# A change to a kernel

A Trainium2 kernel in raw Bass. Each change is traced through the code before it is run; then its result is given, and at the end why.

## The inputs

From the reference program:

~~~python
kernel_name = 'mk_sandwich_d1_jaxref_r4_4a7449'
_drawn_inputs = setup_inputs
def setup_inputs(seed: int=0):
    np.random.seed(seed)
    _w = jnp.asarray
    def _L0_attn_setup():
        import jax, jax.numpy as jnp
        import numpy as np
        import math
        HIDDEN = 512
        NUM_HEADS = 16
        HEAD_SIZE = HIDDEN // NUM_HEADS
        BATCH = 2
        SEQ = 512
        key = jax.random.key(seed)
        k_x, k_wq, k_bq, k_wo, k_bo = jax.random.split(key, 5)
        scale_in = 1.0 / math.sqrt(HIDDEN)
        return {'x': jax.random.normal(k_x, (BATCH, SEQ, HIDDEN), dtype=jnp.float32), 'Wqkv': jax.random.normal(k_wq, (HIDDEN, 3 * HIDDEN), dtype=jnp.float32) * scale_in, 'bqkv': jax.random.normal(k_bq, (3 * HIDDEN,), dtype=jnp.float32) * 0.01, 'Wo': jax.random.normal(k_wo, (HIDDEN, HIDDEN), dtype=jnp.float32) * scale_in, 'bo': jax.random.normal(k_bo, (HIDDEN,), dtype=jnp.float32) * 0.01}
    _L0_attn_in = _L0_attn_setup()
    def _L0_ffn_setup():
        import jax, jax.numpy as jnp
        import numpy as np
        ZERO_POINT = 128.0
        def _dequant(wq, scale):
            return (wq.astype(jnp.float32) - ZERO_POINT) * scale[:, None]
        key = jax.random.key(seed)
        ks = jax.random.split(key, 7)
        H, I = (512, 2048)
        B, S = (2, 512)
        hidden_state = jax.random.normal(ks[0], (B, S, H), dtype=jnp.float32)
        gate_w = jax.random.randint(ks[1], (I, H), 0, 64, dtype=jnp.int32)
        up_w = jax.random.randint(ks[2], (I, H), 0, 64, dtype=jnp.int32)
        down_w = jax.random.randint(ks[3], (H, I), 0, 64, dtype=jnp.int32)
        gate_scale = jax.random.uniform(ks[4], (I,), dtype=jnp.float32) * 0.02
        up_scale = jax.random.uniform(ks[5], (I,), dtype=jnp.float32) * 0.02
        down_scale = jax.random.uniform(ks[6], (H,), dtype=jnp.float32) * 0.02
        return {'hidden_state': hidden_state, 'gate_w': gate_w, 'gate_scale': gate_scale, 'up_w': up_w, 'up_scale': up_scale, 'down_w': down_w, 'down_scale': down_scale}
    _L0_ffn_in = _L0_ffn_setup()
    _d = {'L0_attn_x': _L0_attn_in['x'], 'L0_attn_Wqkv': _L0_attn_in['Wqkv'], 'L0_attn_bqkv': _L0_attn_in['bqkv'], 'L0_attn_Wo': _L0_attn_in['Wo'], 'L0_attn_bo': _L0_attn_in['bo'], 'L0_ffn_gate_w': _L0_ffn_in['gate_w'], 'L0_ffn_gate_scale': _L0_ffn_in['gate_scale'], 'L0_ffn_up_w': _L0_ffn_in['up_w'], 'L0_ffn_up_scale': _L0_ffn_in['up_scale'], 'L0_ffn_down_w': _L0_ffn_in['down_w'], 'L0_ffn_down_scale': _L0_ffn_in['down_scale']}
    _x0 = _d['L0_attn_x']
    _d['L0_attn_x'] = jax.random.normal(jax.random.fold_in(jax.random.key(seed), 1), (4, 1024, 512), dtype=_x0.dtype)
    del _x0
    return _d
def setup_inputs(seed=0):
    import zlib
    import numpy as np
    out = dict(_drawn_inputs(seed))
    spreads = {}
    factors = {}
    for name, (base, spread) in spreads.items():
        noise = np.random.default_rng([zlib.crc32(name.encode()), seed]).standard_normal(out[name].shape)
        drawn = base * np.exp(spread * noise) if base else spread * noise
        out[name] = jnp.asarray(drawn.astype(out[name].dtype))
    for name, factor in factors.items():
        out[name] = (out[name] * factor).astype(out[name].dtype)
    return out
~~~

## The kernel

This version passes the check below.

~~~python
from contextlib import ExitStack
import concourse.bass as bass
from concourse import mybir
from concourse.alu_op_type import AluOpType as ALU
F32 = mybir.dt.float32
F32R = mybir.dt.float32r
F16 = mybir.dt.float16
BF16 = mybir.dt.bfloat16
I32 = mybir.dt.int32
ACT = mybir.ActivationFunctionType
AX = mybir.AxisListType
B, S, D = 4, 1024, 512
NH, HD = 16, 32
I = 2048
EPS = 1e-5
NG = 4 * B
XS = 1024.0
T = 4096.0
MROW = 32768.0
class Tok:
    def __init__(self, eng, value=None):
        self.eng, self.value, self.used = eng, value, False
class Queues:
    def __init__(self, nc, ctx):
        self.nc = nc
        self.q = {e: [] for e in ("pe", "act", "dve", "pool", "sp")}
        self.sem = {e: ctx.enter_context(nc.semaphore("s_" + e)) for e in ("pe", "act", "dve", "pool")}
        self.ctx = ctx
        self.n = {}
    def op(self, eng, fn, *waits):
        t = Tok(eng)
        for w in waits:
            if w is not None:
                w.used = True
        self.q[eng].append((fn, [w for w in waits if w is not None], t))
        return t
    def stream(self, name):
        self.sem[name] = self.ctx.enter_context(self.nc.semaphore(name))
        self.n[name] = 0
        return name
    def dma(self, stream, out, in_, *waits):
        self.n[stream] += 16
        t = Tok(stream, self.n[stream])
        s = self.sem[stream]
        self.q["sp"].append((lambda e: e.dma_start(out, in_).then_inc(s, 16), [w for w in waits if w is not None], None))
        for w in waits:
            if w is not None:
                w.used = True
        return t
    def count(self):
        for e in ("pe", "act", "dve", "pool"):
            v = 0
            for _, _, t in self.q[e]:
                if t.used:
                    v += 1
                t.value = v
    def run(self, eng, e):
        seen = {}
        for fn, waits, t in self.q[eng]:
            need = {}
            for w in waits:
                need[w.eng] = max(need.get(w.eng, 0), w.value)
            for s, v in need.items():
                if seen.get(s, 0) < v:
                    e.wait_ge(self.sem[s], v)
                    seen[s] = v
            ins = fn(e)
            if t is not None and t.used:
                ins.then_inc(self.sem[eng], 1)
class Ring:
    def __init__(self, bufs):
        self.bufs, self.last, self.i = bufs, [()] * len(bufs), 0
    def take(self):
        k = self.i % len(self.bufs)
        self.i += 1
        return k, self.bufs[k], self.last[k]
    def free(self, k, *toks):
        self.last[k] = toks
def build(nc, x, wqkv, bqk, bqkv, wo, bo, wg, wu, gs, us, wd, ds, out):
    ctx = ExitStack()
    with ctx:
        Q = Queues(nc, ctx)
        op, dma = Q.op, Q.dma
        base = (nc.sbuf_base + 63) // 64 * 64
        end = nc.sbuf_usable_end
        class Map:
            def __init__(self, at):
                self.at = at
            def __call__(self, name, shape, dt):
                n = 4 if dt in (F32, F32R, I32) else 2
                for s in shape[1:]:
                    n *= s
                t = nc.alloc_sbuf_tensor_at(name, shape, dt, offset=self.at)
                self.at += (n + 31) // 32 * 32
                assert self.at <= end, (name, self.at, end)
                return t
        fence = ctx.enter_context(nc.sbuf_tensor("fence", [128, (end - base) // 4 - 32], F32))
        A = Map(base)
        a0 = A.at
        W = [A(f"w{p}", [128, 4, 1536], F16) for p in "hl"]
        xT = [A(f"xT{p}", [128, 4, S], F16) for p in "hl"]
        stage0 = A("stage0", [128, 2, 2, S], F16)
        V0 = A("v0", [128, 8, 512], F32)
        a1 = A.at
        V = [V0, A("v1", [128, 8, 512], F32)]
        a2 = A.at
        packs = [[A(f"{c}pack{i}", [128, 4, S], F16) for c in "qk"] for i in range(2)]
        Pt = A("pt", [128, 2, 4, 512], F32)
        stage1 = A("stage1", [128, 2, 2, S], F16)
        tq = A("tq", [128, 2, 512], F32)
        a3 = A.at
        WO = [A(f"wo{p}", [128, 4, 512], F16) for p in "hl"]
        atT = [A(f"at{p}", [128, 4, S], F16) for p in "hl"]
        atf = A("atf", [128, 512], F32)
        rec = A("rec", [128, 512], F32)
        xin = A("xin", [128, 2, 512], F32)
        xn = A("xn", [128, 2, 512], F32)
        xr = A("xr", [128, 2, 512], F32)
        yt = A("yt", [128, 512], F32)
        x1 = A("x1", [128, 2, 512], F32)
        x2s = A("x2s", [128, 2, 2, 4, 128], F16)
        bo_b = A("bo_b", [128, 512], F32)
        bv_b = A("bv_b", [128, 512], F32)
        ident = A("ident", [128, 128], F32)
        id16 = A("id16", [128, 128], F16)
        low = A("low", [128, 128], F16)
        ones = A("ones", [128, 32], F32)
        onesb = A("onesb", [128, 128], BF16)
        mcol = A("mcol", [128, 2, 48], F32)
        mt = A("mt", [32, 128], F32)
        mt16 = A("mt16", [32, 2, 128], F16)
        bcol = A("bcol", [128, 8], F32)
        abcol = A("abcol", [128, 8], F32)
        nrm = A("nrm", [128, 64], F32)
        half = A("half", [128, 8], F32)
        st = A("st", [128, 3, 6], F32)
        mv = A("mv", [128, 6, 2], F32)
        rs = A("rs", [128, 6, 2], F32)
        gsc = A("gsc", [128, 16], F32)
        usc = A("usc", [128, 16], F32)
        raw = A("raw", [128, 2, 1024], I32)
        Bm = Map(a0)
        GU = Bm("gu", [128, 4, 2, I], F16)
        WD = Bm("wd", [128, 16, 512], F32R)
        assert Bm.at <= a1
        R0 = Map(a2)
        wraw = R0("wraw", [128, 3, 4, 512], F32)
        woraw = R0("woraw", [128, 4, 512], F32)
        braw = R0("braw", [128, 1536], F32)
        R1 = Map(a1)
        sq = R1("sq", [128, 4, 2048], BF16)
        Bm = Map(a1)
        x2in = Bm("x2in", [128, 2, 4, 2, 4, 128], F16)
        x1in = Bm("x1in", [128, 2, 4, 512], F32)
        sg = Bm("sg", [128, 2, 512], F32)
        hf = Bm("hf", [128, 2, 512], F32)
        hh = Bm("hh", [128, 4, 512], F32R)
        hl = Bm("hl", [128, 4, 512], F32R)
        ds_b = Bm("ds_b", [128, 512], F32)
        yy = Bm("yy", [128, 4, 512], F32)
        assert Bm.at <= a3, (Bm.at, a3)
        ps = ctx.enter_context(nc.psum_tensor("ps", [128, 8, 512], F32))
        x1d = nc.dram_tensor("x1d", (B * S, D), F32, kind="Internal").ap()
        x2d = nc.dram_tensor("x2d", (B * S // 128, 128, 1024), F16, kind="Internal").ap()
        xf = x.rearrange("b s d -> (b s) d")
        of = out.rearrange("b s d -> (b s) d")
        banks = Ring([ps[:, i, :] for i in range(6)])
        sbanks = banks
        NUM, DEN = ps[:, 6, :], ps[:, 7, :]
        s_w = [Q.stream(f"d_w{i}") for i in range(6)]
        s_raw = [Q.stream(f"d_raw{i}") for i in range(2)]
        s_x = [Q.stream(f"d_x{i}") for i in range(2)]
        s_xr = [Q.stream(f"d_xr{i}") for i in range(2)]
        s_p = [Q.stream(f"d_p{i}") for i in range(2)]
        s_m = [Q.stream(f"d_m{i}") for i in range(2)]
        s_o1 = [Q.stream(f"d_o1{i}") for i in range(2)]
        s_o2 = [Q.stream(f"d_o2{i}") for i in range(2)]
        s_i = [Q.stream(f"d_i{i}") for i in range(2)]
        s_out = [Q.stream(f"d_out{i}") for i in range(4)]
        s_st = {}
        c0 = op("pool", lambda e: e.memset(ident[:], 0.0))
        t_id = op("pool", lambda e: e.affine_select(out=ident[:], in_=ident[:], compare_op=ALU.not_equal, fill=1.0,
                                                    base=0, pattern=[[-1, 128]], channel_multiplier=1), c0)
        c1 = op("pool", lambda e: e.memset(id16[:], 0.0))
        t_i16 = op("pool", lambda e: e.affine_select(out=id16[:], in_=id16[:], compare_op=ALU.not_equal, fill=MROW,
                                                     base=0, pattern=[[-1, 128]], channel_multiplier=1), c1)
        c2 = op("pool", lambda e: e.memset(low[:], 0.0))
        t_low = op("pool", lambda e: e.affine_select(out=low[:], in_=low[:], compare_op=ALU.is_ge, fill=-65504.0,
                                                     base=0, pattern=[[1, 128]], channel_multiplier=-1), c2)
        t_ones = op("pool", lambda e: e.memset(ones[:], 1.0))
        t_onesb = op("pool", lambda e: e.memset(onesb[:], 1.0))
        op("pool", lambda e: e.memset(half[:, 0:6], -0.5))
        t_half = op("pool", lambda e: e.memset(half[:, 6:8], 0.5))
        xload = {}
        def load_x(t):
            k = t % 2
            xload[t] = dma(s_x[k], xin[:, k, :], xf[t * 128:(t + 1) * 128, :], *xin_free[k])
        xin_free = [(), ()]
        load_x(0)
        load_x(1)
        wv = wqkv.rearrange("(c p) n -> p c n", p=128)
        d_w = [dma(s_w[0], wraw[:, 0, :, :], wv[:, :, 0:512])]
        dma(s_w[4], braw[:], bqkv.partition_broadcast(128))
        d_b0 = dma(s_w[4], bcol[:], bqk)
        st_free = [None] * 3
        mv_i = [0]
        def layernorm_stats(src, slot, scale, *waits):
            m = mv_i[0] % 6
            mv_i[0] += 1
            a = op("dve", lambda e: e.bn_stats(st[:, slot, :], src), *waits)
            b = op("dve", lambda e: e.bn_aggr(mv[:, m, :], st[:, slot, :]), a)
            c = op("pool", lambda e: e.tensor_scalar(rs[:, m, 0:1], mv[:, m, 1:2], EPS, scale ** -2, ALU.add, ALU.mult), b)
            d = op("pool", lambda e: e.tensor_tensor(rs[:, m, 1:2], rs[:, m, 0:1], half[:, 0:1], ALU.pow), c, t_half)
            return m, d
        t_W = {}
        lastread = [None]
        xT_w = {}
        xT_r = []
        xn_free = [(), ()]
        ln = {}
        xn_i = [0]
        def ln1_stats(t):
            ln[t] = layernorm_stats(xin[:, t % 2, :], 0, XS, xload[t])
        def normed(src, stat, *waits):
            m, r = stat
            k = xn_i[0] % 2
            xn_i[0] += 1
            return k, op("dve", lambda e: e.tensor_scalar(xn[:, k, :], src, mv[:, m, 0:1], rs[:, m, 1:2],
                                                          ALU.subtract, ALU.mult), r, *xn_free[k], *waits)
        def turned(k, a):
            kb, bk, fr = banks.take()
            for c in range(4):
                mm = op("pe", lambda e, c=c: e.transpose(bk[:, c * 128:(c + 1) * 128], xn[:, k, c * 128:(c + 1) * 128],
                                                        ident[:]), a, t_id, *fr)
            xn_free[k] = (mm,)
            return kb, bk.rearrange("p (c n) -> p c n", c=4), mm
        def ln1_norm(t):
            k, a = normed(xin[:, t % 2, :], ln[t])
            xin_free[t % 2] = (a,)
            if t + 2 < 32:
                load_x(t + 2)
            ln[t] = k, a
        def ln1_turn(t):
            col = (t % 8) * 128
            kb, src, mm = turned(*ln[t])
            h = op("act", lambda e: e.activation(xT[0][:, :, col:col + 128], src, ACT.Copy), mm, *xT_r)
            l = op("dve", lambda e: e.tensor_tensor(xT[1][:, :, col:col + 128], src, xT[0][:, :, col:col + 128],
                                                    ALU.subtract), h)
            banks.free(kb, l)
            xT_w[t] = l
        def staged(stages, items):
            n = len(stages)
            def at(i):
                for s in reversed(range(n)):
                    if 0 <= i - s < len(items):
                        stages[s](items[i - s])
            return [lambda i=i: at(i) for i in range(len(items) + n - 1)]
        LN1 = (ln1_stats, ln1_norm, ln1_turn)
        first_ln = staged(LN1, list(range(8)))
        first_ln[0]()
        first_ln[1]()
        d_w.append(dma(s_w[1], wraw[:, 1, :, :], wv[:, :, 512:1024]))
        first_ln[2]()
        first_ln[3]()
        d_w.append(dma(s_w[2], wraw[:, 2, :, :], wv[:, :, 1024:1536]))
        N_ = lambda a, b: nrm[:, a:b]
        rawof = lambda m: wraw[:, m, :, :] if m < 3 else woraw[:]
        t_b2 = op("act", lambda e: e.activation(braw[:], braw[:], ACT.Square), d_b0)
        t_bm = op("dve", lambda e: e.tensor_reduce(N_(4, 7), braw[:].rearrange("p (m n) -> p m n", m=3), AX.X, ALU.max),
                  t_b2)
        t_om = {}
        t_inv = {}
        def column_norms(m):
            t_sq = op("act", lambda e: e.activation(sq[:, :, m * 512:(m + 1) * 512], rawof(m), ACT.Square), d_w[m])
            k, bk, fr = banks.take()
            for c in range(4):
                mm = op("pe", lambda e, c=c: e.matmul(bk, onesb[:], sq[:, c, m * 512:(m + 1) * 512],
                                                      start=c == 0, stop=c == 3), t_sq, t_onesb, *fr)
            mx = op("dve", lambda e: e.reduce_max(N_(m, m + 1), bk, AX.X), mm)
            banks.free(k, mx)
            p1 = op("pool", lambda e: e.tensor_scalar(N_(8 + m, 9 + m), N_(m, m + 1), 1e-30, 2.0 ** -26,
                                                      ALU.max, ALU.mult), mx)
            t_om[m] = op("pool", lambda e: e.tensor_tensor(N_(12 + m, 13 + m), N_(8 + m, 9 + m), half[:, 0:1], ALU.pow),
                         p1, t_half)
            t_inv[m] = op("dve", lambda e: e.reciprocal(N_(28 + m, 29 + m), N_(12 + m, 13 + m)), t_om[m])
            if m == 3:
                return
            p3 = op("pool", lambda e: e.tensor_scalar(N_(22 + m, 23 + m), N_(m, m + 1), float(D), None, ALU.mult), mx)
            p4 = op("pool", lambda e: e.tensor_tensor(N_(16 + m, 17 + m), N_(22 + m, 23 + m), N_(4 + m, 5 + m),
                                                      ALU.add), p3, t_bm)
            sc_, lo_ = (2.0 / T ** 2, 2.0 ** -16) if m < 2 else (2.0 / 2.0 ** 26, 1e-30)
            p5 = op("pool", lambda e: e.tensor_scalar(N_(25 + m, 26 + m), N_(16 + m, 17 + m), sc_, lo_,
                                                      ALU.mult, ALU.max), p4)
            p7 = op("pool", lambda e: e.tensor_tensor(N_(19 + m, 20 + m), N_(25 + m, 26 + m), half[:, 0:1], ALU.pow), p5)
            t_al[m] = p7
            t_ial[m] = op("dve", lambda e: e.reciprocal(N_(40 + m, 41 + m), N_(19 + m, 20 + m)), p7)
        t_al = {}
        t_ial = {}
        t_q = {}
        def qk_scale(m):
            op("dve", lambda e: e.scalar_tensor_tensor(out=N_(32 + m, 33 + m), in0=N_(28 + m, 29 + m), scalar=1.0 / XS,
                                                       in1=N_(19 + m, 20 + m), op0=ALU.mult, op1=ALU.mult),
               t_inv[m], t_al[m])
            t_q[m] = op("dve", lambda e: e.tensor_scalar(abcol[:, 4 * m:4 * m + 4], bcol[:, 4 * m:4 * m + 4],
                                                         N_(19 + m, 20 + m), None, ALU.mult), d_b0, t_al[m])
        def vo_scale():
            op("dve", lambda e: e.scalar_tensor_tensor(out=N_(36, 37), in0=N_(40, 41), scalar=float(HD) ** -0.5,
                                                       in1=N_(41, 42), op0=ALU.mult, op1=ALU.mult), t_ial[0], t_ial[1])
            op("dve", lambda e: e.tensor_scalar(N_(34, 35), N_(30, 31), 1.0 / XS, None, ALU.mult), t_inv[2])
            return op("dve", lambda e: e.tensor_tensor(N_(35, 36), N_(31, 32), N_(42, 43), ALU.mult), t_inv[3], t_ial[2])
        c_v, c_o, esc, beta = N_(34, 35), N_(35, 36), N_(36, 37), N_(21, 22)
        def split(m):
            src = rawof(m)
            dst = [w[:, :, m * 512:(m + 1) * 512] if m < 3 else w[:] for w in (W if m < 3 else WO)]
            om = N_(12 + m, 13 + m)
            for c in range(4):
                a = op("act", lambda e, c=c: e.activation(dst[0][:, c, :], src[:, c, :], ACT.Copy, scale=om), t_om[m])
                t_W[m] = op("dve", lambda e, c=c: e.scalar_tensor_tensor(out=dst[1][:, c, :], in0=src[:, c, :], scalar=om,
                                                                        in1=dst[0][:, c, :], op0=ALU.mult,
                                                                        op1=ALU.subtract), a)
            return t_W[m]
        column_norms(0)
        first_ln[4]()
        d_w.append(dma(s_w[3], woraw[:], wo.rearrange("(c p) n -> p c n", p=128)))
        column_norms(1)
        first_ln[5]()
        dma(s_w[5], bo_b[:], bo.partition_broadcast(128))
        dma(s_w[5], gsc[:], gs)
        dma(s_w[5], usc[:], us)
        d_b = dma(s_w[5], bv_b[:], bqkv[1024:1536].partition_broadcast(128))
        qk_scale(0)
        split(0)
        first_ln[6]()
        first_ln[7]()
        qk_scale(1)
        split(1)
        first_ln[8]()
        first_ln[9]()
        column_norms(2)
        split(2)
        TERMS = ((0, 0), (1, 0), (0, 1))
        stage_free = [(), ()]
        stages = [stage0, stage1]
        st_w = {}
        tq_free = [(), ()]
        tq_i = [0]
        def qk(n, m, j):
            b, g = divmod(n, 4)
            kb, bk, fr = banks.take()
            f = m * 512 + g * 128
            for i, (a, w) in enumerate(TERMS):
                for c in range(4):
                    mm = op("pe", lambda e, a=a, w=w, c=c, i=i: e.matmul(
                        bk, W[w][:, c, f:f + 128], xT[a][:, c, j * 512:(j + 1) * 512],
                        start=i == 0 and c == 0, stop=i == 2 and c == 3), t_W[m], xT_w[b * 8 + j * 4 + 3], *fr)
            s = tq_i[0] % 2
            tq_i[0] += 1
            stage = stages[n % 2]
            hi = stage[:, m, 0, j * 512:(j + 1) * 512]
            h = op("act", lambda e: e.activation(hi, bk, ACT.Identity, scale=N_(32 + m, 33 + m),
                                                 bias=abcol[:, 4 * m + g:4 * m + g + 1]), mm, t_q[m], *stage_free[n % 2])
            t = op("act", lambda e: e.activation(tq[:, s, :], bk, ACT.Identity, scale=N_(32 + m, 33 + m),
                                                 bias=abcol[:, 4 * m + g:4 * m + g + 1]), mm, *tq_free[s])
            banks.free(kb, t)
            l = op("pool", lambda e: e.tensor_tensor(stage[:, m, 1, j * 512:(j + 1) * 512], tq[:, s, :], hi,
                                                     ALU.subtract), h, t)
            tq_free[s] = (l,)
            st_w[(n, m, j)] = h, l
            xT_r[:] = [mm]
            lastread[0] = mm
        pack_w = {}
        def load_packs(n, *free):
            i = n % 2
            stage = stages[i]
            for m, r, p in ((0, 0, 0), (0, 1, 0), (1, 0, 0), (1, 2, 0), (0, 2, 1), (1, 1, 1)):
                for h in range(4):
                    t = dma(s_p[i], packs[i][m][32 * r:32 * r + 32, h, :], stage[32 * h:32 * h + 32, m, p, :],
                            st_w[(n, m, 1)][p], st_w[(n, m, 0)][p], *free)
            pack_w[n] = t
            stage_free[n % 2] = (t,)
        v_w = {}
        v_free = [(), ()]
        def vproj(t):
            b, tt = divmod(t, 8)
            kb, bk, fr = banks.take()
            for i, (a, w) in enumerate(TERMS):
                for c in range(4):
                    mm = op("pe", lambda e, a=a, w=w, c=c, i=i: e.matmul(
                        bk, xT[a][:, c, tt * 128:(tt + 1) * 128], W[w][:, c, 1024:1536],
                        start=i == 0 and c == 0, stop=i == 2 and c == 3), t_W[2], xT_w[t], *fr)
            v = op("dve", lambda e: e.scalar_tensor_tensor(out=V[b % 2][:, tt, :], in0=bk, scalar=c_v, in1=bv_b[:],
                                                           op0=ALU.mult, op1=ALU.add), mm, t_c, *v_free[b % 2])
            banks.free(kb, v)
            v_w[t] = v
            lastread[0] = mm
        mc_free = [(), ()]
        m_tok = {}
        m_w = {}
        NB = [(0, 0), (0, 1)]
        def mjobs(n):
            lots = []
            for first in (0, 512):
                lots.append([(h, first // 128, first, 128) for h in range(4)])
                for h in (0, 2):
                    lots.append([(h, first // 128 + 1, first, 256), (h + 1, first // 128 + 1, first, 256)])
                for h in range(4):
                    lots.append([(h, first // 128 + 2, first, 384)])
                    lots.append([(h, first // 128 + 3, first, 512)])
            for h in range(4):
                for qb in range(4, 8):
                    lots.append([(h, qb, 0, 512)])
            return [lambda lot=lot: mjob(n, lot) for lot in lots]
        def mjob(n, lot):
            i = n % 2
            qp, kp = packs[i]
            kb, bk, fr = banks.take()
            at = 0
            for h, qb, k0, w in lot:
                diag = k0 + w == (qb + 1) * 128
                mm = op("pe", lambda e, h=h, qb=qb, k0=k0, w=w, at=at, diag=diag: e.matmul(
                    bk[:, at:at + w], qp[0:96, h, qb * 128:(qb + 1) * 128], kp[0:96, h, k0:k0 + w],
                    start=True, stop=not diag), pack_w[n], *fr)
                if diag:
                    mm = op("pe", lambda e, w=w, at=at: e.matmul(
                        bk[:, at + w - 128:at + w], low[:], id16[:], start=False, stop=True), t_low, t_i16)
                at += w
            h0, qb, k0, w = lot[0]
            nh = len(lot)
            col = h0 * 8 + qb if k0 == 0 else 32 + h0 * 4 + qb - 4
            step = 8 if k0 == 0 else 4
            o = mcol[:, i, col:col + step * (nh - 1) + 1:step]
            r = op("dve", lambda e: e.tensor_reduce(o, bk[:, 0:nh * w].rearrange("p (h k) -> p h k", h=nh), AX.X,
                                                    ALU.max), mm, *mc_free[i])
            banks.free(kb, r)
            m_tok[n] = r
        mt_free = [()]
        def mjoin(n):
            i = n % 2
            a = mcol[:, i, 0:32].rearrange("p (h q) -> p h q", h=4)[:, :, 4:8]
            m_tok[n] = op("dve", lambda e: e.tensor_tensor(a, a, mcol[:, i, 32:48].rearrange("p (h q) -> p h q", h=4),
                                                           ALU.max), m_tok[n])
        def mturn(n):
            i = n % 2
            c = m_tok[n]
            kb, bk, fr = banks.take()
            t = op("pe", lambda e: e.transpose(bk[0:32, 0:128], mcol[:, i, 0:32], ident[:]), c, *fr)
            mc_free[i] = (t,)
            f = op("dve", lambda e: e.tensor_scalar(mt[:], bk[0:32, 0:128], -1.0 / MROW, None, ALU.mult), t, *mt_free[0])
            banks.free(kb, f)
            g = op("dve", lambda e: e.tensor_copy(mt16[:, 0, :], mt[:]), f)
            l = op("dve", lambda e: e.tensor_tensor(mt16[:, 1, :], mt[:], mt16[:, 0, :], ALU.subtract), g)
            for p in range(2):
                d = dma(s_m[i], packs[i][0][96 + p:97 + p, :, :].rearrange("o h (q t) -> o (h q) t", q=8),
                        mt16[:, p, :], g, l)
            mt_free[0] = (d,)
            m_w[n] = d
        P = Ring([Pt[:, s, :, :] for s in range(2)])
        last_s = {}
        nd_free = [(), ()]
        at_w = {}
        at_free = [(), ()]
        def scores(n, j, kb, between):
            qp, kp = packs[n % 2]
            off = max(0, kb - 4 * j) * 128
            ks, pt, frp = P.take()
            ex = []
            for h in range(4):
                kk, bk, fr = sbanks.take()
                mm = op("pe", lambda e, h=h, bk=bk: e.matmul(
                    bk[:, off:512], kp[0:98, h, kb * 128:(kb + 1) * 128], qp[0:98, h, j * 512 + off:(j + 1) * 512],
                    start=True, stop=True), m_w[n], pack_w[n], t_k1[n % 2], *fr)
                x = op("act", lambda e, h=h, bk=bk: e.activation(pt[:, h, off:512], bk[:, off:512], ACT.Exp, scale=esc),
                       mm, t_c, *frp)
                sbanks.free(kk, x)
                ex.append(x)
                if h == 3 and kb >= 4 * j:
                    x = op("pool", lambda e: e.affine_select(
                        out=pt[:, :, off:off + 128], in_=pt[:, :, off:off + 128], compare_op=ALU.is_ge, fill=0.0,
                        base=0, pattern=[[0, 4], [1, 128]], channel_multiplier=-1), x)
                    ex = [x] * 4
                for jb in between[h]:
                    jb()
            last_s[n] = mm
            return n, j, kb, off, ks, pt, ex
        def weigh(step, between=()):
            n, j, kb, off, ks, pt, ex = step
            b, g = divmod(n, 4)
            first, last = kb == 0, kb == 4 * j + 3
            fr, frd = nd_free if first else ((), ())
            for h in range(4):
                v = V[b % 2][:, kb, g * 128 + 32 * h:g * 128 + 32 * h + 32]
                op("pe", lambda e, h=h, v=v: e.matmul(NUM[32 * h:32 * h + 32, off:512], v, pt[:, h, off:512],
                                                      start=first, stop=last), ex[h], v_w[b * 8 + kb], *fr)
            for jb in between:
                jb()
            for h in range(4):
                mm = op("pe", lambda e, h=h: e.matmul(DEN[32 * h:32 * h + 32, off:512], ones[:], pt[:, h, off:512],
                                                      start=first, stop=last), t_ones, *frd)
            P.free(ks, mm)
            if not last:
                return
            dn = op("act", lambda e: e.activation(rec[:], DEN, ACT.Copy), mm, *atf_free[0])
            nm = op("dve", lambda e: e.tensor_scalar(atf[:], NUM, beta, None, ALU.mult), mm, *atf_free[0])
            nd_free[0] = (nm,)
            nd_free[1] = (dn,)
            late_jobs.extend([lambda c=c: invert(c, dn) for c in range(4)])
            late_jobs.append(lambda: normalise(n, j, mm, nm))
            if n == NG - 1 and j == 1:
                while late_jobs:
                    late_jobs.pop(0)()
        late_jobs = []
        def invert(c, dn):
            late_w[0] = op("dve", lambda e: e.reciprocal(rec[:, c * 128:c * 128 + 128], rec[:, c * 128:c * 128 + 128]), dn)
        late_w = [None]
        def normalise(n, j, mm, nm):
            b, g = divmod(n, 4)
            cols = slice(j * 512, (j + 1) * 512)
            a = op("dve", lambda e: e.tensor_tensor(atf[:], atf[:], rec[:], ALU.mult), nm, late_w[0])
            h_ = op("pool", lambda e: e.tensor_copy(atT[0][:, g, cols], atf[:]), a, *at_free[j])
            l_ = op("pool", lambda e: e.tensor_tensor(atT[1][:, g, cols], atf[:], atT[0][:, g, cols], ALU.subtract), h_)
            atf_free[0] = (l_,)
            at_w[(b, j)] = l_
            if g == 3 and j == 1:
                v_free[b % 2] = (mm,)
        atf_free = [()]
        xr_w = {}
        xr_free = [(), ()]
        x1_free = [(), ()]
        x2_free = [(), ()]
        store = {}
        def load_xr(t):
            k = t % 2
            xr_w[t] = dma(s_xr[k], xr[:, k, :], xf[t * 128:(t + 1) * 128, :], *xr_free[k])
        def woproj(t):
            b, tt = divmod(t, 8)
            k = t % 2
            kb, bk, fr = banks.take()
            for i, (a, w) in enumerate(TERMS):
                for c in range(4):
                    mm = op("pe", lambda e, a=a, w=w, c=c, i=i: e.matmul(
                        bk, atT[a][:, c, tt * 128:(tt + 1) * 128], WO[w][:, c, :],
                        start=i == 0 and c == 0, stop=i == 2 and c == 3), t_W[3], at_w[(b, tt // 4)], *fr)
            if tt % 4 == 3:
                at_free[tt // 4] = (mm,)
            y = op("dve", lambda e: e.scalar_tensor_tensor(out=yt[:], in0=bk, scalar=c_o, in1=bo_b[:], op0=ALU.mult,
                                                           op1=ALU.add), mm, t_c)
            banks.free(kb, y)
            st1[t] = layernorm_stats(yt[:], 1, 1.0, y)
        st1 = {}
        def residual(t):
            k = t % 2
            m, r = st1[t]
            z = op("dve", lambda e: e.tensor_scalar(x1[:, k, :], yt[:], mv[:, m, 0:1], rs[:, m, 1:2], ALU.subtract,
                                                    ALU.mult), r, *x1_free[k])
            a = op("dve", lambda e: e.tensor_tensor(x1[:, k, :], x1[:, k, :], xr[:, k, :], ALU.add), z, xr_w[t])
            xr_free[k] = (a,)
            if t % 8 < 6:
                load_xr(t + 2)
            store[t, 1] = dma(s_o1[k], x1d[t * 128:(t + 1) * 128, :], x1[:, k, :], a)
            xr2[t] = layernorm_stats(x1[:, k, :], 2, XS, a)
        xr2 = {}
        def norm2(t):
            kx, a = normed(x1[:, t % 2, :], xr2[t])
            x1_free[t % 2] = (a, store[t, 1])
            xr2[t] = kx, a
        def turn2(t):
            k = t % 2
            kb, src, mm = turned(*xr2[t])
            h = op("act", lambda e: e.activation(x2s[:, k, 0, :, :], src, ACT.Copy), mm, *x2_free[k])
            l = op("dve", lambda e: e.tensor_tensor(x2s[:, k, 1, :, :], src, x2s[:, k, 0, :, :], ALU.subtract), h)
            banks.free(kb, l)
            store[t, 2] = dma(s_o2[k], x2d[t], x2s[:, k, :, :, :].rearrange("p a c n -> p (a c n)"), h, l)
            x2_free[k] = (store[t, 2],)
        WOJ = (woproj, residual, norm2, turn2)
        raw_i = [0]
        raw_free = [(), ()]
        t_gu = {}
        t_wd = [None]
        def load_ffn(which, c, free):
            k = raw_i[0] % 2
            raw_i[0] += 1
            if which < 4:
                m, half_ = divmod(which, 2)
                src = (wg, wu)[m][c * 128:(c + 1) * 128, half_ * 1024:(half_ + 1) * 1024]
                dst = GU[:, c, m, half_ * 1024:(half_ + 1) * 1024]
                ra = raw[:, k, :]
            else:
                src = wd.rearrange("(c p) n -> p c n", p=128)[:, 2 * c:2 * c + 2, :]
                dst = WD[:, 2 * c:2 * c + 2, :]
                ra = raw[:, k, :].rearrange("p (c n) -> p c n", c=2)
            d = dma(s_raw[k], ra, src, *raw_free[k])
            t = op("pool" if which % 2 else "dve",
                   lambda e: e.tensor_scalar(dst, ra, -128.0, 1.0, ALU.add, ALU.mult), d, *free)
            raw_free[k] = (t,)
            if which < 4:
                t_gu[which, c] = t
            else:
                t_wd.append(t)
        for m, j in ((0, 0), (0, 1), (1, 0), (1, 1)):
            qk(0, m, j)
        column_norms(3)
        t_c = vo_scale()
        t_k1 = [op("dve", lambda e: e.memset(packs[0][1][96:98, :, :], MROW), t_W[1])]
        load_packs(0, t_W[0], t_W[1])
        split(3)
        t_k1.append(op("dve", lambda e: e.memset(packs[1][1][96:98, :, :], MROW), t_W[3]))
        for t in range(4):
            vproj(t)
        fill = [lambda m=m, j=j: qk(1, m, j) for m in range(2) for j in range(2)]
        fill += [lambda t=t: vproj(t) for t in range(4, 8)]
        for i, job in enumerate(mjobs(0)):
            job()
            if i % 4 == 2 and fill:
                fill.pop(0)()
        mjoin(0)
        mturn(0)
        for job in fill:
            job()
        load_packs(1, t_W[2], t_W[3])
        def spread(jobs, slots):
            out_ = {s: [] for s in range(12)}
            for i, jb in enumerate(jobs):
                out_[slots[i * len(slots) // len(jobs)]].append(jb)
            return out_
        pend = None
        for n in range(NG):
            b, g = divmod(n, 4)
            plans = []
            if g == 0 and b > 0:
                plans.append(spread(staged(WOJ, list(range(8 * b - 8, 8 * b))), [0, 1, 2, 3, 6, 7, 8, 9, 9, 10, 11]))
            if n + 2 < NG:
                plans.append(spread([lambda m=m, j=j: qk(n + 2, m, j) for m in range(2) for j in range(2)],
                                    [0, 1, 2, 3]))
            if n + 1 < NG:
                plans.append(spread(mjobs(n + 1) + [lambda: mjoin(n + 1)], list(range(3, 10))))
                plans.append(spread([lambda: mturn(n + 1)], [10]))
            if b + 1 < B:
                if g == 1:
                    plans.append(spread(staged(LN1, list(range(8 * b + 8, 8 * b + 16))), [4, 4, 5, 6, 7, 8, 9, 10, 11, 11]))
                if g >= 2:
                    t0 = 8 * b + 8 + 4 * (g - 2)
                    plans.append(spread([lambda t=t: vproj(t) for t in range(t0, t0 + 4)], [4, 6, 10, 11]))
            if n == NG - 2:
                jobs = [lambda w=w, c=c: load_ffn(w, c, (lastread[0],)) for c in range(4) for w in range(4)]
                plans.append(spread(jobs, list(range(0, 12))))
            if n == NG - 1:
                jobs = [lambda c=c: load_ffn(4 + c % 2, c, (lastread[0], v_free[0][0], stage_free[0][0], stage_free[1][0])) for c in range(8)]
                plans.append(spread(jobs, list(range(0, 12))))
            steps = [(0, kb) for kb in range(4)] + [(1, kb) for kb in range(8)]
            for s, (j, kb) in enumerate(steps):
                for _ in range(2 if len(late_jobs) == 5 else 1):
                    if late_jobs:
                        late_jobs.pop(0)()
                jobs = [jb for plan in plans for jb in plan[s]]
                lots = [[]] + [jobs[len(jobs) * i // 4:len(jobs) * (i + 1) // 4] for i in range(4)] + [[]]
                cur = scores(n, j, kb, lots)
                if pend is not None:
                    weigh(pend, lots[4])
                for jb in lots[5] if pend is not None else lots[4] + lots[5]:
                    jb()
                pend = cur
            if g == 3:
                load_xr(8 * b)
                load_xr(8 * b + 1)
            if n + 2 < NG:
                load_packs(n + 2, last_s[n])
        weigh(pend)
        tail = pend[6] + [P.last[pend[4]][0], last_s[NG - 1]]
        in_w = {}
        in_free = [(), ()]
        def load_in(Tt, *w):
            k = Tt % 2
            if True:
                dma(s_i[k], x2in[:, k, :, :, :, :].rearrange("p s a c n -> p s (a c n)"),
                    x2d[4 * Tt:4 * Tt + 4].rearrange("s p f -> p s f"), *[store[t, 2] for t in range(4 * Tt, 4 * Tt + 4)], *in_free[k], *w)
            in_w[Tt] = dma(s_i[k], x1in[:, k, :, :],
                           x1d[Tt * 512:(Tt + 1) * 512, :].rearrange("(s p) n -> p s n", p=128),
                           *[store[t, 1] for t in range(4 * Tt, 4 * Tt + 4)])
        s_ds = Q.stream("d_ds")
        load_in(0, *tail)
        load_in(1, *tail)
        d_ds = dma(s_ds, ds_b[:], ds.partition_broadcast(128), *tail)
        gub = Ring([ps[:, i, :] for i in range(4)])
        for i in range(4):
            gub.free(i, *banks.last[i])
        ACC = [ps[:, i, :] for i in range(4, 8)]
        acc_free = [banks.last[4], banks.last[5], nd_free[0], nd_free[1]]
        banks = gub
        tail_jobs = staged(WOJ, list(range(24, 32)))
        h_free = [()] * 4
        sg_free = [(), ()]
        hf_free = [(), ()]
        yy_free = [()] * 4
        hw = {}
        def gate_up(n):
            Tt, i = divmod(n, 16)
            k = Tt % 2
            bks = []
            for m in range(2):
                kb, bk, fr = gub.take()
                for p in range(2):
                    for c in range(4):
                        mm = op("pe", lambda e, m=m, p=p, c=c, bk=bk: e.matmul(
                            bk, GU[:, c, m, i * 128:(i + 1) * 128], x2in[:, k, :, p, c, :],
                            start=p == 0 and c == 0, stop=p == 1 and c == 3),
                            in_w[Tt], *[t_gu[w, c] for w in (2 * m, 2 * m + 1)], *fr)
                bks.append((kb, bk, mm))
            if i == 15:
                in_free[k] = (mm,)
            (kg, bg, mg), (ku, bu, mu) = bks
            s = n % 2
            a = op("act", lambda e: e.activation(sg[:, s, :], bg, ACT.Silu, scale=gsx[:, i:i + 1]), mg, t_gs,
                   *sg_free[s])
            gub.free(kg, a)
            h = op("dve", lambda e: e.scalar_tensor_tensor(out=hf[:, s, :], in0=bu, scalar=usx[:, i:i + 1],
                                                           in1=sg[:, s, :], op0=ALU.mult, op1=ALU.mult),
                   mu, a, t_us, *hf_free[s])
            gub.free(ku, h)
            sg_free[s] = (h,)
            q = n % 4
            u = op("act", lambda e: e.activation(hh[:, q, :], hf[:, s, :], ACT.Copy), h, *h_free[q])
            l = op("dve", lambda e: e.tensor_tensor(hl[:, q, :], hf[:, s, :], hh[:, q, :].bitcast(F32),
                                                    ALU.subtract), u)
            hf_free[s] = (l,)
            hw[n] = l
        t_us = op("dve", lambda e: e.tensor_scalar(usc[:], usc[:], 1.0 / XS, None, ALU.mult), d_b)
        t_gs = op("dve", lambda e: e.tensor_scalar(gsc[:], gsc[:], 1.0 / XS, None, ALU.mult), d_b)
        gsx, usx = gsc, usc
        def down(n):
            Tt, i = divmod(n, 16)
            q = n % 4
            for s in range(4):
                for p in range(2):
                    src = (hh, hl)[p]
                    mm = op("pe", lambda e, s=s, src=src, p=p: e.matmul(
                        ACC[s], src[:, q, s * 128:(s + 1) * 128], WD[:, i, :],
                        start=i == 0 and p == 0, stop=i == 15 and p == 1), hw[n], *t_wd[1:],
                        *(acc_free[s] if i == 0 else ()))
                if i == 15:
                    finish(Tt, s, mm)
                    later.append(lambda s=s: finish2(Tt, s))
            h_free[q] = (mm,)
        fin_free = [()]
        later = []
        def finish(Tt, s, mm):
            y = op("dve", lambda e: e.tensor_tensor(yy[:, s, :], ACC[s], ds_b[:], ALU.mult), mm, d_ds, *yy_free[s])
            acc_free[s] = (y,)
            yw[s] = y
        yw = {}
        def finish2(Tt, s):
            k = Tt % 2
            m, r = layernorm_stats(yy[:, s, :], 0, 1.0, yw[s])
            z = op("dve", lambda e: e.tensor_scalar(yy[:, s, :], yy[:, s, :], mv[:, m, 0:1], rs[:, m, 1:2],
                                                    ALU.subtract, ALU.mult), r)
            a = op("dve", lambda e: e.tensor_tensor(yy[:, s, :], yy[:, s, :], x1in[:, k, s, :], ALU.add), z, in_w[Tt])
            in_free[k] = in_free[k] + (a,)
            t = Tt * 4 + s
            yy_free[s] = (dma(s_out[s], of[t * 128:(t + 1) * 128, :], yy[:, s, :], a),)
            if s == 3 and Tt + 2 < 8:
                load_in(Tt + 2)
        for n in range(128 + 2):
            if n < 128:
                if n == 0:
                    for job in tail_jobs[:4]:
                        job()
                elif n < 8:
                    tail_jobs[3 + n]()
                gate_up(n)
            if n >= 2:
                down(n - 2)
            if later and n % 2 or n > 128:
                later.pop(0)()
            while n > 128 and later:
                later.pop(0)()
        Q.q["sp"].append((lambda e: None, [yy_free[s][0] for s in range(4)] + [store[30, 1], store[31, 1], store[30, 2], store[31, 2]], None))
        Q.count()
        block = ctx.enter_context(nc.Block())
        @block.tensor
        def _(e):
            Q.run("pe", e)
        @block.scalar
        def _(e):
            Q.run("act", e)
        @block.vector
        def _(e):
            Q.run("dve", e)
        @block.gpsimd
        def _(e):
            Q.run("pool", e)
        @block.sync
        def _(e):
            Q.run("sp", e)
def kernel(L0_attn_x, L0_attn_Wqkv, L0_attn_bqkv, L0_attn_Wo, L0_attn_bo, L0_ffn_gate_w, L0_ffn_gate_scale,
           L0_ffn_up_w, L0_ffn_up_scale, L0_ffn_down_w, L0_ffn_down_scale):
    import numpy as np
    import concourse.bacc as bacc
    from concourse.bass_utils import run_bass_kernel_spmd
    c = np.ascontiguousarray
    arrays = {
        "x": c(L0_attn_x),
        "wqkv": c(L0_attn_Wqkv),
        "bqk": c(np.asarray(L0_attn_bqkv)[0:1024].reshape(8, 128).T),
        "bqkv": c(L0_attn_bqkv),
        "wo": c(L0_attn_Wo),
        "bo": c(L0_attn_bo),
        "wg": c(np.asarray(L0_ffn_gate_w).T),
        "wu": c(np.asarray(L0_ffn_up_w).T),
        "gs": c(np.asarray(L0_ffn_gate_scale).reshape(16, 128).T),
        "us": c(np.asarray(L0_ffn_up_scale).reshape(16, 128).T),
        "wd": c(np.asarray(L0_ffn_down_w).T),
        "ds": c(L0_ffn_down_scale),
    }
    nc = bacc.Bacc("TRN2", target_bir_lowering=False, num_devices=1)
    args = {k: nc.dram_tensor("in_" + k, a.shape, mybir.dt.from_np(a.dtype), kind="ExternalInput").ap()
            for k, a in arrays.items()}
    out = nc.dram_tensor("out_x", (B, S, D), F32, kind="ExternalOutput").ap()
    build(nc, out=out, **args)
    r = run_bass_kernel_spmd(nc, [{"in_" + k: a for k, a in arrays.items()}], core_ids=[0])
    return r.results[0]["out_x"]
~~~

## The check

Each version is built for the chip and then run in the instruction-level simulator with its race detector on. The run must end, and the outputs must be finite and agree with the reference within bounds. A version can fail by a data race, a semaphore race, a deadlock, NaN or inf, wrong values, a read of memory that it has not written, or a refusal by the build. The simulator fills memory that was never written with NaN and refuses most reads of bytes that still belong to an earlier tile.

## Change 1, to the kernel above

~~~diff
--- before.py
+++ after.py
@@ -138,11 +138,12 @@
         rs = A("rs", [128, 6, 2], F32)
         gsc = A("gsc", [128, 16], F32)
         usc = A("usc", [128, 16], F32)
-        raw = A("raw", [128, 2, 1024], I32)
+        acc = A("acc", [128, 4, 512], F32)
         Bm = Map(a0)
         GU = Bm("gu", [128, 4, 2, I], F16)
         WD = Bm("wd", [128, 16, 512], F32R)
         assert Bm.at <= a1
+        raw = Map(a3 - 8192)("raw", [128, 2, 1024], I32)
         R0 = Map(a2)
         wraw = R0("wraw", [128, 3, 4, 512], F32)
         woraw = R0("woraw", [128, 4, 512], F32)
@@ -158,7 +159,7 @@
         hl = Bm("hl", [128, 4, 512], F32R)
         ds_b = Bm("ds_b", [128, 512], F32)
         yy = Bm("yy", [128, 4, 512], F32)
-        assert Bm.at <= a3, (Bm.at, a3)
+        assert Bm.at <= a3 - 8192, (Bm.at, a3)
         ps = ctx.enter_context(nc.psum_tensor("ps", [128, 8, 512], F32))
         x1d = nc.dram_tensor("x1d", (B * S, D), F32, kind="Internal").ap()
         x2d = nc.dram_tensor("x2d", (B * S // 128, 128, 1024), F16, kind="Internal").ap()
@@ -464,16 +465,27 @@
             off = max(0, kb - 4 * j) * 128
             ks, pt, frp = P.take()
             ex = []
+            summed = kb in SUMMED[j]
+            added = adds[kb] = []
             for h in range(4):
                 kk, bk, fr = sbanks.take()
                 mm = op("pe", lambda e, h=h, bk=bk: e.matmul(
                     bk[:, off:512], kp[0:98, h, kb * 128:(kb + 1) * 128], qp[0:98, h, j * 512 + off:(j + 1) * 512],
                     start=True, stop=True), m_w[n], pack_w[n], t_k1[n % 2], *fr)
                 x = op("act", lambda e, h=h, bk=bk: e.activation(pt[:, h, off:512], bk[:, off:512], ACT.Exp, scale=esc),
-                       mm, t_c, *frp)
+                       mm, t_c, *[f[h] for f in frp])
                 sbanks.free(kk, x)
+                if kb >= 4 * j and summed:
+                    x = op("pool", lambda e, h=h: e.affine_select(
+                        out=pt[:, h, off:off + 128], in_=pt[:, h, off:off + 128], compare_op=ALU.is_ge, fill=0.0,
+                        base=0, pattern=[[1, 128]], channel_multiplier=-1), x)
                 ex.append(x)
-                if h == 3 and kb >= 4 * j:
+                if summed and kb > 0:
+                    src = prev_p[0] if kb == 1 else acc
+                    su = op("pool", lambda e, h=h: e.tensor_tensor(acc[:, h, off:512], src[:, h, off:512],
+                                                                   pt[:, h, off:512], ALU.add), x, *acc_free[0])
+                    added.append(su)
+                if h == 3 and kb >= 4 * j and not summed:
                     x = op("pool", lambda e: e.affine_select(
                         out=pt[:, :, off:off + 128], in_=pt[:, :, off:off + 128], compare_op=ALU.is_ge, fill=0.0,
                         base=0, pattern=[[0, 4], [1, 128]], channel_multiplier=-1), x)
@@ -481,24 +493,48 @@
                 for jb in between[h]:
                     jb()
             last_s[n] = mm
-            return n, j, kb, off, ks, pt, ex
+            prev_p[0] = pt
+            return n, j, kb, off, ks, pt, ex, added, summed
+        SUMMED = ((), (0, 1, 2, 3))
+        prev_p = [None]
+        acc_free = [()]
+        acc_w = [None]
+        den = {"first": True}
+        adds = {}
         def weigh(step, between=()):
-            n, j, kb, off, ks, pt, ex = step
+            n, j, kb, off, ks, pt, ex, added, summed = step
             b, g = divmod(n, 4)
             first, last = kb == 0, kb == 4 * j + 3
-            fr, frd = nd_free if first else ((), ())
+            fr, frd = nd_free
+            fr = fr if first else ()
+            pv = []
             for h in range(4):
                 v = V[b % 2][:, kb, g * 128 + 32 * h:g * 128 + 32 * h + 32]
-                op("pe", lambda e, h=h, v=v: e.matmul(NUM[32 * h:32 * h + 32, off:512], v, pt[:, h, off:512],
-                                                      start=first, stop=last), ex[h], v_w[b * 8 + kb], *fr)
+                pv.append(op("pe", lambda e, h=h, v=v: e.matmul(NUM[32 * h:32 * h + 32, off:512], v, pt[:, h, off:512],
+                                                                start=first, stop=last), ex[h], v_w[b * 8 + kb], *fr))
             for jb in between:
                 jb()
-            for h in range(4):
-                mm = op("pe", lambda e, h=h: e.matmul(DEN[32 * h:32 * h + 32, off:512], ones[:], pt[:, h, off:512],
-                                                      start=first, stop=last), t_ones, *frd)
-            P.free(ks, mm)
+            if added:
+                acc_w[0] = added
+            if not summed:
+                lot = [(pt, off, ())]
+                if SUMMED[j] and kb == max(SUMMED[j]) + 1:
+                    lot.insert(0, (acc, 0, acc_w[0]))
+                for src, o, w in lot:
+                    st_ = den["first"]
+                    for h in range(4):
+                        mm = op("pe", lambda e, h=h, src=src, o=o, st_=st_: e.matmul(
+                            DEN[32 * h:32 * h + 32, o:512], ones[:], src[:, h, o:512],
+                            start=st_, stop=last and src is pt), t_ones, *(w and [w[h]]), *(frd if st_ else ()))
+                    if src is acc:
+                        acc_free[0] = (mm,)
+                    den["first"] = False
+                P.free(ks, [mm] * 4)
+            else:
+                P.free(ks, pv, adds[max(kb, 1)])
             if not last:
                 return
+            den["first"] = True
             dn = op("act", lambda e: e.activation(rec[:], DEN, ACT.Copy), mm, *atf_free[0])
             nm = op("dve", lambda e: e.tensor_scalar(atf[:], NUM, beta, None, ALU.mult), mm, *atf_free[0])
             nd_free[0] = (nm,)
@@ -641,6 +677,7 @@
                     t0 = 8 * b + 8 + 4 * (g - 2)
                     plans.append(spread([lambda t=t: vproj(t) for t in range(t0, t0 + 4)], [4, 6, 10, 11]))
             if n == NG - 2:
+                raw_free[:] = [(stage_free[0][0], stage_free[1][0], tq_free[0][0], tq_free[1][0])] * 2
                 jobs = [lambda w=w, c=c: load_ffn(w, c, (lastread[0],)) for c in range(4) for w in range(4)]
                 plans.append(spread(jobs, list(range(0, 12))))
             if n == NG - 1:
@@ -665,7 +702,7 @@
             if n + 2 < NG:
                 load_packs(n + 2, last_s[n])
         weigh(pend)
-        tail = pend[6] + [P.last[pend[4]][0], last_s[NG - 1]]
+        tail = pend[6] + [P.last[pend[4]][0][3], last_s[NG - 1]]
         in_w = {}
         in_free = [(), ()]
         def load_in(Tt, *w):
~~~

### Trace

1. The hunks, in order.
 - Layout: `raw` (8192 bytes per partition) leaves the end of map A and `acc` [128,4,512] F32 (8192 bytes) takes its place. `raw` is placed at `a3 - 8192`, and the FFN map's limit becomes `a3 - 8192`.
 - `scores`: per-head slot waits `[f[h] for f in frp]`, a per-head mask when summed, Pool adds into `acc`, and one joint mask otherwise.
 - State: `SUMMED`, `prev_p`, `acc_free`, `acc_w`, `den`, `adds`.
 - `weigh`: DEN matmuls are dropped for summed steps, one set over `acc` is added, and `P.free` takes per-head lists.
 - `n == NG - 2`: `raw_free` is seeded. `tail` indexes `[0][3]`.

2. Layout bytes from a0. W takes 24576, xT brings 40960, stage0 49152, V0 65536 (a1), v1 81920 (a2), packs 114688, Pt 131072, stage1 139264, tq 143360 (a3). So `raw` covers 135168 to 143360, which is the m=1 half of stage1 and all of tq. The FFN map adds 16384+16384+4096+4096+8192+8192+2048+8192 = 67584, ending at 133120, below 135168. R0 ends at 120832. Map A keeps its total, since 8192 replaces 8192. Space closes.

3. Can a `load_ffn` DMA hit live stage1 or tq? The last `qk` (n+2 = 15) runs in iteration 13, and `load_packs(15)` closes that iteration. `raw_free` is seeded while the plans of n=14 are made, so `stage_free[1][0]` is the last of those DMAs. Its value is the whole stream's count, which includes all 24 DMAs. The `tq_free` tokens are the Pool subtractions that read tq, which waited for the ACT writes. Both buffers `k` receive the tuple. Closed by `raw_free[:] = [(...)] * 2`.

4. P ring, j=1: kb 0..7 use slots 0,1,0,1,0,1,0,1. `weigh(kb=0)` runs after `scores(kb=1)`, so `adds[max(0,1)]` is the fresh list of four. Slot 0 is then freed by `pv` and `adds[1]`, which covers the kb=1 add that reads `prev_p[0]`. Kb=1 frees with `adds[1]`, kb=2 with `adds[2]`, kb=3 with `adds[3]`. Each list has four entries, so `f[h]` is in range, and the initial `()` gives no wait. In the other branch `[mm] * 4` fits too. All these tokens precede their consumers in program order, so no cycle of waits forms.

5. Masks. `SUMMED[0]` is empty and summed kb at j=1 are 0..3, below 4*j = 4, so the new per-head `affine_select` is never emitted. The diagonal steps keep the joint mask. That mask waits for the h=3 exp; earlier ACT exps precede it in ACT's strict FIFO, and the exp waited for the readers of the old slot.

6. DEN. For j=0, kb=0 uses start for four heads, each in its own quadrant, after `frd`. For j=1, nothing is written until kb=4: `acc` goes first with start over 0:512 and waits `acc_w[0][h]`, then pt of kb=4 without start. Kb=7 has `stop=last and src is pt`. `acc_w` was set to `adds[3]` by `weigh(kb=3)`, and the kb=4 step has an empty `added`, so it stays. `frd` is the ACT read of DEN from j=0. The sum is pt0+pt1+pt2+pt3 plus kb 4..7, the same total. By the Trainium skill's PSUM page, start clears a bank only on the quadrants written, so the four heads stay apart. Values close.

7. Legality: the adds are fp32 SBUF operands on Pool, with no PSUM. `acc` is written at kb=1 over all 512 columns (off=0) before any read. `src` in the lambda is the call's own local and is constant within it.

8. `acc` across n: the kb=1 add of n+1 waits `acc_free[0]`, the PE token of the last DEN matmul over `acc`, which itself waited for `adds[3]`. Closed.

9. `acc` within one n: who orders the adds? An add waits only `x, *acc_free[0]`, never the preceding add, yet for kb ≥ 2 it reads `acc` in place.
 - Kb=2, head h: its exp uses slot 0, freed by `adds[1]`, so ACT waits for `adds[1][h]` and Pool waits for that exp. Ordered by semaphores.
 - Kb=3, head h: its exp uses slot 1, freed at kb=1 with `adds[max(1,1)]` = `adds[1]`. The writer it must follow is `adds[2][h]`, and the frees of kb=2 go to slot 0, first met at kb=4.

10. Could another path carry `adds[2]` to kb=3? At n=0 these are steps s=6 and s=7. Plans there hold only `mjobs(1)` (PE and DVE), since `qk` sits at 0..3; `mturn` is at 10; no LN1 or WOJ jobs run for g=0, b=0. `late_jobs` pop an `invert` at each step, on DVE waiting for ACT, and `normalise` comes at s=8. The PE score matmul waits for banks freed by ACT or DVE. None of these waits for Pool's kb=2 adds. So `adds[3][h]` reads and rewrites `acc[:, h, :]` after `adds[2][h]` with only Pool program order between them.

11. Does program order suffice? The Trainium skill's GPSIMD page says core k starts instruction N+1 once its share of N is finished, and warns about reads of partitions that another core wrote. These adds keep each partition on its own core, with three other adds between, so on silicon the value should hold. That page does not say how a detector treats a same-engine dependency without a wait. The kernel elsewhere waits on its own Pool tokens for such chains: `affine_select` waits `c0`, p4 waits `p3`, and `l_` waits `h_`. The new chain is the one Pool read after write without any such edge.

12. `tail`: the tuple keeps `ex` at index 6 and `ks` at index 4. `P.last[ks]` is `([mm]*4,)`, so `[0][3]` is the last matmul. Closed. FFN buffers over Pt follow it, and the summed reads of Pt ended before the DEN matmul over `acc`.

13. Weighing. Layout, ring lists, DEN flags and the reuse under `raw` all close. What stays open is step 10: on every schedule the kb=3 add lacks a semaphore edge from the kb=2 add on the same bytes of `acc`. If the detector demands an edge inside one engine, it is met at n=0, j=1, kb=3. If Pool's order counts, nothing else is seen to fail. The forecast leans to a data race, with real doubt.

Verdict before the run: it fails with a data race (chance of passing: 42 in 100).

### Result

The version failed with a data race.

~~~text
RaceCondition: Single-core race (core 0)
READ(acc_94) without proper synchronization with prior op WRITE(acc_94) which is Pool instruction #72, but this READ is only synchronized with Pool instructions through #71.
Prior Instruction I-17210 :  PL TensorTensor wait:S[s_act]>=79 out=[dt.float32@acc_94_set:[[2048, 128], [1, 512]]] in=[dt.float32@acc_94_set:[[2048, 128], [1, 512]], dt.float32@pt_60_set:[[4096, 128], [1, 512]]] op=AluOpType.add  update:S[s_pool]++1
Current Instruction I-17218 :  PL TensorTensor wait:S[s_act]>=83 out=[dt.float32@acc_94_set:[[2048, 128], [1, 512]]] in=[dt.float32@acc_94_set:[[2048, 128], [1, 512]], dt.float32@pt_60_set+2048:[[4096, 128], [1, 512]]] op=AluOpType.add  update:S[s_pool]++1
~~~

## Trying a fix

Step 10 found this. Pool #72 (I-17210, slot 0) is kb=2, head 0; I-17218, at pt+2048 in slot 1, is kb=3, head 0, synchronized only through #71, the kb=1 add of head 3. Its waits `x, *acc_free[0]` need the preceding kb's add of that head.

~~~diff
--- before.py
+++ after.py
@@ -484,5 +484,6 @@
                     src = prev_p[0] if kb == 1 else acc
                     su = op("pool", lambda e, h=h: e.tensor_tensor(acc[:, h, off:512], src[:, h, off:512],
-                                                                   pt[:, h, off:512], ALU.add), x, *acc_free[0])
+                                                                   pt[:, h, off:512], ALU.add), x, *acc_free[0],
+                            *adds[kb - 1][h:h + 1])
                     added.append(su)
                 if h == 3 and kb >= 4 * j and not summed:
~~~

For kb=2 and kb=3 the slice names the same head's previous add, so Pool waits for its completion before touching `acc` again. At kb=1, `adds[0]` is the fresh empty list, and `acc_free[0]` covers the older reader. Each new wait points backward in Pool's queue, so no cycle forms, and `count` numbers the tokens. The space is unchanged. The remaining risk is a later hidden fault under `raw` or in DEN, whose ordering traces closed. Chance of passing: 91 in 100.

The patched version passed the check.

The run confirms that one missing edge, from each head's kb=2 add to its kb=3 add, was all the check objected to; the patched version was not run on a chip. The patch cures the fault and keeps the change whole. The wait at kb=2 is redundant, because the exp in `x` already waited for `adds[1][h]` through slot 0; the edge at kb=3 is the needed one. In every other printed Pool chain the read waits for the write's own token or for a later Pool token, as the reads of `half[:, 0:1]` in `layernorm_stats` do with `t_half`.

## Why change 1 failed

The rule, that a Pool read after a Pool write needs proper synchronization beyond Pool's own program order, comes from the message. Before the change no Pool instruction kept a running sum: PE accumulated each step's `pt` into DEN. The Trainium skill's GPSIMD page describes a hazard where a different core wrote the partitions. Both adds cover the same 128 partitions from the same start, so each core reads back what it wrote itself and that hazard does not arise here; what is shown is the checker's objection.

The trace in hindsight. The forecast was right. Steps 9 and 10 decided it, and both hold: the kb=3 exp brings the tokens of kb=1, and no plan at s=6 or s=7 brings another edge. Step 11 left open how the checker treats one engine's own order; the result settles that this order alone does not satisfy it, and the three adds between the pair did not either. The patched version keeps the layout, ring lists, DEN flags and the reuse under `raw`, and it passed, so the check finds no second fault beside this one.

To carry over. When a change makes a Pool instruction accumulate in place over ring steps, trace which earlier token each of its waits really carries. The slot waits guard the slot's earlier users and need not carry the previous add; where no chain of waits carries it, as at kb=3, the running sum needs a wait of its own on the step just before, or an explicit drain.
